# A change to a kernel

A Trainium2 kernel in raw Bass. Each change is traced through the code before it is run; then its result is given, and at the end why.

## The inputs

The reference program's inputs, by name, type and shape:

~~~text
L0_attn_x: float32 [2, 512, 256]
L0_attn_Wq: float32 [3, 256, 256]
L0_attn_Wk: float32 [3, 256, 256]
L0_attn_Wv: float32 [3, 256, 256]
L0_attn_fc_w: float32 [256, 256]
L0_attn_fc_b: float32 [256]
L0_ffn_W_up: float32 [1024, 256]
L0_ffn_W_gate: float32 [1024, 256]
L0_ffn_W_down: float32 [256, 1024]
L1_attn_W_Q: float32 [16, 256, 128]
L1_attn_W_K: float32 [16, 256, 128]
L1_attn_W_V: float32 [16, 256, 128]
L1_attn_W_O: float32 [16, 128, 256]
L1_attn_b_Q: float32 [16, 128]
L1_attn_b_K: float32 [16, 128]
L1_attn_b_V: float32 [16, 128]
L1_attn_b_O: float32 [256]
L1_ffn_weight: float32 [256, 256]
L1_ffn_bias: float32 [256]
~~~

## The kernel

This version passes the check below. Parts that the changes do not touch are left out, as marked.

~~~python
from contextlib import ExitStack
import concourse.bass as bass
from concourse import mybir
F32 = mybir.dt.float32
F32R = mybir.dt.float32r
BF16 = mybir.dt.bfloat16
ALU = mybir.AluOpType
ACT = mybir.ActivationFunctionType
AX = mybir.AxisListType
RADD = bass.bass_isa.ReduceOp.add
P = 128
D = 256
KD = D // P
HALVES = 2
SEQ = 512
CT = SEQ // P
TILES = HALVES * CT
EPS = 1e-5
H0 = 3
DE = 1024
ECH = DE // P
FFN_STEPS = HALVES * ECH
H1 = 16
DH = 128
PAIRS = H1 // 2
WINDOWS = 2 * H1
QSCALE = float(1.0 / (DH ** 0.5))
MASKED = -1e30
W_COLS = KD * 2 * DH
PACK = 4 * W_COLS + 6
QMAX = 127.0
QMIN = -128.0
ROUND = 1.5 * 2.0 ** 23
def build(nc, x, wq0, wk0, wv0, fcT, fcb, wupT, wgateT, wdownT, pack1, bo1, qw, qb, out):
    ctx = ExitStack()
    with ctx:
        def sb(name, shape, dt=F32, where=ctx):
            return where.enter_context(nc.sbuf_tensor(name, shape, dt))
        def sem(name):
            return ctx.enter_context(nc.semaphore(name))
        X = sb("X", [P, TILES, D])
        XN = sb("XN", [P, CT, D])
# ... lines 43 to 68 left out
        tnhalf = sb("tnhalf", [P, 3])
        gdscale = sb("gdscale", [P, 1])
        stage = sb("stage", [P, PACK])
        W_hi = sb("W_hi", [P, 3, KD, 2 * DH], F32R)
# ... lines 73 to 103 left out
        SIL = sb("SIL", [P, 3, SEQ])
        HID = sb("HID", [P, 3, SEQ])
# ... lines 106 to 110 left out
        K_lo = sb("K_lo", [P, 2, SEQ], F32R)
        V_hi = sb("V_hi", [P, TILES, 2 * DH], F32R)
        V_lo = sb("V_lo", [P, TILES, 2 * DH], F32R)
        PR = sb("PR", [P, CT, SEQ])
        PT_hi = sb("PT_hi", [P, CT, SEQ], F32R)
        PT_lo = sb("PT_lo", [P, CT, SEQ], F32R)
        Z_hi = sb("Z_hi", [P, 2, SEQ], F32R)
# ... lines 118 to 126 left out
        XQ_b = sb("XQ_b", [P, TILES, D], BF16)
        XQT = sb("XQT", [P, TILES, KD, P], BF16)
        OUT = sb("OUT", [P, TILES, D])
        bank = [ctx.enter_context(nc.psum_tensor(f"bank{i}", [P, 512], F32)) for i in range(8)]
        ld_x = [sem(f"ld_x{b}") for b in range(HALVES)]
        ld_qk0 = [sem(f"ld_qk0_{h}") for h in range(H0)]
        ld_v0, ld_bias, ld_qw = sem("ld_v0"), sem("ld_bias"), sem("ld_qw")
        ld_w = [sem(f"ld_w{i}") for i in range(3)]
        ld_pack = sem("ld_pack")
        st_out = sem("st_out")
        table_set = sem("table_set")
        pool_step, consts, masks = sem("pool_step"), sem("consts"), sem("masks")
        ln_stats, ln_aggr, ln_var = sem("ln_stats"), sem("ln_aggr"), sem("ln_var")
        ln_rstd, ln_norm = sem("ln_rstd"), sem("ln_norm")
        xt_psum, xt_hi, xt_lo = sem("xt_psum"), sem("xt_hi"), sem("xt_lo")
        x_biased, x_added = sem("x_biased"), sem("x_added")
        qw_step, qw_diag = sem("qw_step"), sem("qw_diag")
        qw_psum, qw_done = sem("qw_psum"), sem("qw_done")
        pj0_psum, pj0_hi, pj0_done = sem("pj0_psum"), sem("pj0_hi"), sem("pj0_done")
        s0_psum, s0_max, s0_exp = sem("s0_psum"), sem("s0_max"), sem("s0_exp")
        e0_hi, e0_lo, r0 = sem("e0_hi"), sem("e0_lo"), sem("r0")
        o0_psum = sem("o0_psum")
        t_abs, t_sum, t_step, t_neg, t_ready = (sem(n) for n in ("t_abs", "t_sum", "t_step", "t_neg", "t_ready"))
        up_psum, gate_psum, silu_done, prod_done = (sem(n) for n in ("up_psum", "gate_psum", "silu_done", "prod_done"))
        hid_hi, hid_lo, down_done = sem("hid_hi"), sem("hid_lo"), sem("down_done")
        wa_hi, wa_dve, wa_pool = sem("wa_hi"), sem("wa_dve"), sem("wa_pool")
        wb_dve, wb_pool, bv_ready = sem("wb_dve"), sem("wb_pool"), sem("bv_ready")
        pj_psum, pj_hi, pj_lo = sem("pj_psum"), sem("pj_hi"), sem("pj_lo")
        s_psum, s_max, s_exp, s_rec, p_norm = (sem(n) for n in ("s_psum", "s_max", "s_exp", "s_rec", "p_norm"))
        t_psum, pt_hi, t_free = sem("t_psum"), sem("pt_hi"), sem("t_free")
        z_psum, z_hi, z_free = sem("z_psum"), sem("z_hi"), sem("z_free")
        o_psum, o_free = sem("o_psum"), sem("o_free")
        q_absmax, q_scale, q_inv, q_clip, q_round = (
            sem(n) for n in ("q_absmax", "q_scale", "q_inv", "q_clip", "q_round"))
        q_ready, qt_psum, qt_done, y_psum = (sem(n) for n in ("q_ready", "qt_psum", "qt_done", "y_psum"))
        y_scaled, y_weighted = sem("y_scaled"), sem("y_weighted")
        y_product = sem("y_product")
        y_out, y_done = sem("y_out"), sem("y_done")
        block = ctx.enter_context(nc.Block())
        def steps(text):
            return [(step[0], int(step[1])) for step in text.split()]
        EVEN_PE = steps("T0 T1 O0 S0 T2 T3 S1 Q0 S2 O1 A0 K1 S3 V2")
        EVEN_ACT = steps("T0 T1 W2 O0 S0 T2 T3 S1 Q0 S2 O1 A0 K1 S3")
        EVEN_DVE = steps("T0 T1 S0 W2 O0 T2 T3 S1 Q0 S2 O1 A0 K1 S3")
        ODD_PE = steps("T0 T1 S0 Q0 T2 T3 S1 S2 K1 A0 S3 V2")
        ODD_ACT = steps("T0 T1 W2 S0 Q0 T2 T3 S1 S2 K1 A0 S3")
        ODD_DVE = steps("T0 T1 S0 W2 Q0 T2 T3 S1 S2 K1 A0 S3")
        ORDERS = {"pe": (EVEN_PE, ODD_PE), "act": (EVEN_ACT, ODD_ACT), "dve": (EVEN_DVE, ODD_DVE)}
        def window_work(engine, ww, first=False, last=False):
            order = ORDERS[engine][ww % 2]
            if last and ww == 2:
                order = [step for step in order if step[0] != "A"] + (steps("A0") if engine == "pe" else [])
            if last and ww == 3 and engine != "pe":
                order = steps("T0 T1 T2 T3 B0 A0")
            for kind, c in order:
                if first and kind == "O":
                    continue
                if last and ((ww >= 2 and kind in "QKV") or (ww == 3 and kind in "SW")):
                    continue
                yield kind, c
        LN_BANKS = {0: (0, 1), 1: (6, 7), 2: (0, 1), 3: (0, 1), 4: (0, 1), 5: (6, 7)}
        GF_USES = 2 * H0
        def y_use(s, j):
            return GF_USES + (j if s == 0 else 2 + 6 * (s - 1) + CT + j)
        def v_use(s, m):
            return GF_USES + 2 + 6 * s + m
        def pj0_bank(use):
            return bank[3 + use % 3]
        def q_bank(t):
            return bank[3 * (t % 2)][:].bitcast(BF16)
        GROUPS = ((0, CT), (CT, CT + 2), (CT + 2, TILES))
        POOL_TILE = CT - 1
        def z_bank(w):
            return bank[1 if isinstance(w, int) and w == WINDOWS - 1 else 6]
        def out_bank(last, r):
            return bank[5 if last and r == 1 else 7]
        def split_mm(pe, dst, a_hi, a_lo, b_hi, b_lo, first, last, share=False):
            pe.matmul(dst, a_hi, b_hi, start=first, stop=False, skip_group_check=share)
            pe.matmul(dst, a_hi, b_lo, start=False, stop=False, skip_group_check=share)
            return pe.matmul(dst, a_lo, b_hi, start=False, stop=last, skip_group_check=share)
        def half_cols(b, c=0, n=CT):
            return slice(b * SEQ + c * P, b * SEQ + (c + n) * P)
        @block.sync
        def _(sp):
            for h in range(H0):
                sp.dma_start(Wk_sb[:, KD * h:KD * (h + 1), :],
                             wk0[h].rearrange("(k p) e -> p k e", p=P)).then_inc(ld_qk0[h], 16)
                if h == 0:
                    sp.dma_start(X[:, 0:CT, :], x[0].rearrange("(c p) d -> p c d", p=P)).then_inc(ld_x[0], 16)
            sp.dma_start(Wv_sb[:], wv0.rearrange("h (k p) e -> p (h k) e", p=P)).then_inc(ld_v0, 16)
            sp.dma_start(fcT_sb[:], fcT.rearrange("(k p) o -> p k o", p=P)).then_inc(ld_v0, 16)
            sp.dma_start(X[:, CT:TILES, :], x[1].rearrange("(c p) d -> p c d", p=P)).then_inc(ld_x[1], 16)
            for i, w in enumerate((wupT, wgateT)):
                sp.dma_start(wraw[:, i, :].rearrange("p (k e) -> p k e", k=KD),
                             w.rearrange("(k p) e -> p k e", p=P)).then_inc(ld_w[i], 16)
            sp.dma_start(wraw[:, 2, :].rearrange("p (k d) -> p k d", k=ECH),
                         wdownT.rearrange("(k p) d -> p k d", p=P)).then_inc(ld_w[2], 16)
            sp.dma_start(stage[:], pack1[0]).then_inc(ld_pack, 16)
            with sp.Fori(1, PAIRS) as p:
# ... lines 226 to 228 left out
            stores = ((y_done, POOL_TILE, 0, POOL_TILE), (y_done, POOL_TILE + 2, *GROUPS[1]),
                      (y_out, 1, POOL_TILE, CT), (y_done, POOL_TILE + 4, *GROUPS[2]))
            for ready, count, t0, t1 in stores:
                sp.wait_ge(ready, count)
                rows = slice(t0 % CT * P, (t0 % CT + t1 - t0) * P)
                sp.dma_start(out[t0 // CT, rows, :].rearrange("(c p) d -> p c d", p=P),
                             OUT[:, t0:t1, :]).then_inc(st_out, 16)
            sp.wait_ge(st_out, 16 * len(stores))
        @block.tensor
        def _(pe):
            def layernorm_turn(k):
                b = k % 2
                b0, b1 = LN_BANKS[k]
                for c in range(CT):
                    pe.wait_ge(ln_norm, CT * k + c + 1)
                    for j, bk in enumerate((b0, b1)):
                        mm = pe.transpose(bank[bk][:, c * P:(c + 1) * P], XN[:, c, j * P:(j + 1) * P], ident[:])
                mm.then_inc(xt_psum, 1)
            pe.wait_ge(consts, 1)
            for g in range(GF_USES):
                h = g % H0
                pe.wait_ge(*((ld_qk0[h], 32) if g < H0 else (ld_v0, 32)))
                if g == 2:
                    layernorm_turn(0)
# ... lines 253 to 255 left out
                for e in range(KD):
                    for d in range(KD):
                        if g < H0:
                            lhs, rhs = Wq_sb[:, KD * h + d, e * P:(e + 1) * P], Wk_sb[:, KD * h + d, :]
                        else:
                            lhs, rhs = Wv_sb[:, KD * h + d, e * P:(e + 1) * P], fcT_sb[:, d, :]
                        mm = pe.matmul(dst[:, e * D:(e + 1) * D], lhs, rhs, start=(d == 0), stop=(d == KD - 1))
                mm.then_inc(pj0_psum, 1)
            def int8_weights():
                pe.wait_ge(qw_diag, 1)
                for j in range(KD):
                    mm = pe.matmul(bank[6][:, j * P:(j + 1) * P], ones[:], diag[:, j, :], start=True, stop=True)
                mm.then_inc(qw_psum, 1)
                pe.wait_ge(qw_diag, 2)
                turned = bank[7][:].bitcast(BF16)
                for o in range(KD):
                    for d in range(KD):
                        mm = pe.transpose(turned[:, d * D + o * P:d * D + (o + 1) * P],
                                          wq_b[:, o, d * P:(d + 1) * P], ident_b[:])
                mm.then_inc(qw_psum, 1)
            def project_y(s):
                b, h = divmod(s, H0)
                pe.wait_ge(xt_lo, 2 * (b + 1))
                for j in range(KD):
                    use = y_use(s, j)
                    pe.wait_ge(pj0_done, use - 2)
                    for k in range(KD):
                        mm = split_mm(pe, pj0_bank(use)[:], GF_hi[:, h, k, j * P:(j + 1) * P],
                                      GF_lo[:, h, k, j * P:(j + 1) * P], XT_hi[:, k, half_cols(b)],
                                      XT_lo[:, k, half_cols(b)], k == 0, k == KD - 1)
                    mm.then_inc(pj0_psum, 1)
            def scores0(s, m):
                b, h = divmod(s, H0)
                i = CT * s + m
                if i >= 3:
                    pe.wait_ge(s0_exp, i - 2)
                for k in range(KD):
                    mm = split_mm(pe, bank[i % 3][:], XT_hi[:, k, half_cols(b, m, 1)], XT_lo[:, k, half_cols(b, m, 1)],
                                  Y_hi[:, k, :], Y_lo[:, k, :], k == 0, k == KD - 1)
                mm.then_inc(s0_psum, 1)
            def values0(s, m):
                b, h = divmod(s, H0)
                use = v_use(s, m)
                pe.wait_ge(pj0_done, use - 2)
                for k in range(KD):
                    mm = split_mm(pe, pj0_bank(use)[:, 0:D], XT_hi[:, k, half_cols(b, m, 1)],
                                  XT_lo[:, k, half_cols(b, m, 1)], GF_hi[:, H0 + h, k, :], GF_lo[:, H0 + h, k, :],
                                  k == 0, k == KD - 1)
                mm.then_inc(pj0_psum, 1)
            def attend0(s):
                b, h = divmod(s, H0)
                if s == 0:
                    pe.wait_ge(xt_lo, 4)
                elif h == 0:
                    pe.wait_ge(qw_done, 2)
                for m in range(CT):
# ... lines 312 to 322 left out
            for s in range(steps0):
# ... lines 324 to 334 left out
                if s == H0:
                    pe.wait_ge(x_added, CT)
                    int8_weights()
                if s + 1 < steps0:
                    project_y(s + 1)
                else:
                    pe.wait_ge(s0_exp, CT * steps0)
                    layernorm_turn(2)
# ... lines 343 to 357 left out
            def down(q):
                b, e = divmod(q, ECH)
                pe.wait_ge(hid_lo, q + 1)
                if e == 0:
                    pe.wait_ge(x_added, CT * (HALVES + b))
                for c in range(CT):
                    dst = bank[6 + c // 2][:, (c % 2) * D:(c % 2 + 1) * D]
                    pe.matmul(dst, HID_hi[:, q % 3, c * P:(c + 1) * P], T_down[:, e, :],
                              start=(e == 0 and c % 2 == 0), stop=False, skip_group_check=True)
                    mm = pe.matmul(dst, HID_lo[:, q % 3, c * P:(c + 1) * P], T_down[:, e, :],
                                   start=False, stop=(e == ECH - 1), skip_group_check=True)
                mm.then_inc(down_done, 1)
# ... lines 370 to 378 left out
            def project_qk(w, ww, which):
                b, h = divmod(ww % 4, 2)
                use3 = 3 * ww + which
                first_pair = isinstance(w, int) and w < 2
                if not (first_pair and use3 < 2):
                    pe.wait_ge(pj_lo, 3 * w + which - 1)
                for k in range(KD):
                    cols = slice(h * DH, (h + 1) * DH)
                    mm = split_mm(pe, bank[use3 % 2][:], W_hi[:, which, k, cols], W_lo[:, which, k, cols],
                                  XT_hi[:, k, half_cols(b)], XT_lo[:, k, half_cols(b)], k == 0, k == KD - 1)
                mm.then_inc(pj_psum, 1)
            def project_v(w, ww):
                b, part = divmod(ww % 4, 2)
                use3 = 3 * ww + 2
                pe.wait_ge(pj_lo, 3 * w + 1)
                for i in range(2):
                    c = 2 * part + i
                    for k in range(KD):
                        mm = split_mm(pe, bank[use3 % 2][:, i * 2 * DH:(i + 1) * 2 * DH],
                                      XT_hi[:, k, half_cols(b, c, 1)], XT_lo[:, k, half_cols(b, c, 1)],
                                      W_hi[:, 2, k, :], W_lo[:, 2, k, :], k == 0, k == KD - 1)
                mm.then_inc(pj_psum, 1)
            def scores(w, ww, c):
# ... lines 402 to 410 left out
                m0 = max(c - 1, 0) * P
                pe.matmul(dst[:, m0:m0 + 2 * P], ident_r[:], causal[:, P:3 * P] if c == 0 else causal[:, 0:2 * P],
                          start=False, stop=False, skip_group_check=True)
                pe.matmul(dst[:, 0:n], Q_hi[:, slot, cols], K_lo[:, slot, 0:n], start=False, stop=False)
                pe.matmul(dst[:, 0:n], Q_lo[:, slot, cols], K_hi[:, slot, 0:n], start=False,
                          stop=True).then_inc(s_psum, 1)
            def turn(w, c):
                pe.wait_ge(p_norm, 4 * w + c + 1)
                pe.wait_ge(t_free, 4 * w + c + 1)
                for j in range(c + 1):
                    mm = pe.transpose(bank[4 + c % 2][:, j * P:(j + 1) * P], PR[:, c, j * P:(j + 1) * P], ident[:])
                mm.then_inc(t_psum, 1)
            def attend(w, ww, p):
# ... lines 424 to 429 left out
                for j in range(CT):
                    q0 = min(j * P, SEQ - 2 * P)
                    v = (slice(None), CT * b + j, slice(h * DH, (h + 1) * DH))
                    mm = split_mm(pe, z_bank(w)[:, q0:SEQ], V_hi[v], V_lo[v], PT_hi[:, j, q0:SEQ], PT_lo[:, j, q0:SEQ],
                                  j == 0, j == CT - 1, share=True)
                mm.then_inc(z_psum, 1)
# ... lines 436 to 448 left out
            def window(p, ww, first=False, last=False):
                w = 4 * p + ww
                for kind, c in window_work("pe", ww, first, last):
                    if kind == "T":
                        turn(w, c)
                    elif kind == "S":
                        scores(w + 1, ww + 1, c)
                    elif kind == "A":
                        attend(w, ww % 4, p + ww // 4)
                    elif kind == "V":
                        if ww == 2:
                            pe.wait_ge(wa_pool, 2 * p + 4)
                        project_v(w + 2, ww + 2)
                    elif kind == "O":
                        project_out(p, 0 if ww == 2 else 1, c)
                    elif kind in "QK":
                        if ww == 2:
                            pe.wait_ge(wa_dve, 2 * p + 3 + c)
# ... lines 467 to 472 left out
            def int8_linear(g):
# ... lines 474 to 480 left out
                for t in range(*GROUPS[g]):
                    pe.wait_ge(qt_done, t + 1)
                    if t >= 2:
                        pe.wait_ge(*((y_scaled, t - 1) if t - 2 < CT else (y_product, t - 1 - CT)))
                    for k in range(KD):
                        mm = pe.matmul(bank[1 + t % 2][:, 0:D], XQT[:, t, k, :], wqT[:, k, :],
# ... lines 487 to 515 left out
        def _(act):
# ... lines 517 to 522 left out
            def layernorm_hi(k):
                b = k % 2
                act.wait_ge(xt_psum, k + 1)
                for j, bk in enumerate(LN_BANKS[k]):
                    act.copy(XT_hi[:, j, half_cols(b)], bank[bk][:]).then_inc(xt_hi, 1)
            for g in range(GF_USES):
                act.wait_ge(pj0_psum, g + 1)
                act.mul(GF_hi[:, g, :, :].rearrange("p k e -> p (k e)"), pj0_bank(g)[:],
                        1.0 / D ** 0.5 if g < H0 else 1.0 / H0).then_inc(pj0_hi, 1)
                if g == 1:
                    layernorm_hi(0)
            def y_hi(s):
                for j in range(KD):
                    use = y_use(s, j)
                    act.wait_ge(pj0_psum, use + 1)
                    act.copy(Y_hi[:, j, :], pj0_bank(use)[:]).then_inc(pj0_hi, 1)
            y_hi(0)
            for s in range(HALVES * H0):
                def exp0(m):
                    i = CT * s + m
                    act.wait_ge(s0_max, i + 1)
                    if s > 0:
                        act.wait_ge(e0_lo, CT * (s - 1) + m + 1)
                    act.activation(E0[:, m, :], bank[i % 3][:], ACT.Exp, bias=nmax0[:, m:m + 1], scale=1.0,
                                   accum_out=sum0[:, m:m + 1]).then_inc(s0_exp, 1)
                def v_hi(m):
                    use = v_use(s, m)
                    act.wait_ge(pj0_psum, use + 1)
                    act.wait_ge(r0, CT * s + m + 1)
                    act.activation(V0_hi[:, m, :], pj0_bank(use)[:, 0:D], ACT.Copy,
                                   scale=rec0[:, m:m + 1]).then_inc(pj0_hi, 1)
# ... lines 554 to 564 left out
            def silu(q):
                act.wait_ge(up_psum, q + 1)
                if q >= 3:
                    act.wait_ge(prod_done, q - 2)
                act.activation(SIL[:, q % 3, :], bank[2 + q % 2][:], ACT.Silu, scale=tscale[:, 0:1]).then_inc(silu_done, 1)
            def hidden_hi(q):
                act.wait_ge(prod_done, q + 1)
                if q >= 3:
                    act.wait_ge(down_done, q - 2)
                act.copy(HID_hi[:, q % 3, :], HID[:, q % 3, :]).then_inc(hid_hi, 1)
# ... lines 575 to 589 left out
            def project_hi(w, ww, which):
                b, h = divmod(ww % 4, 2)
                use3 = 3 * ww + which
                act.wait_ge(pj_psum, 3 * w + which + 1)
                src = bank[use3 % 2][:]
                if which == 2:
                    t0 = CT * b + 2 * h
                    ins = act.copy(V_hi[:, t0:t0 + 2, :].rearrange("p t e -> p (t e)"), src)
                else:
                    dst = (Q_hi, K_hi)[which][:, ww % 2, :]
                    ins = act.activation(dst, src, ACT.Identity, bias=bqk[:, 2 * which + h:2 * which + h + 1], scale=1.0)
                ins.then_inc(pj_hi, 1)
            def exp1(w, c):
                act.wait_ge(s_max, 4 * w + c + 1)
                act.activation(PR[:, c, 0:(c + 1) * P], bank[2 + c % 2][:, 0:(c + 1) * P], ACT.Exp,
                               bias=nmax1[:, c:c + 1], scale=1.0, accum_out=sum1[:, c:c + 1]).then_inc(s_exp, 1)
            def probs_hi(w, c):
                act.wait_ge(t_psum, 4 * w + c + 1)
                act.copy(PT_hi[:, 0:c + 1, c * P:(c + 1) * P],
                         bank[4 + c % 2][:, 0:(c + 1) * P].rearrange("p (j q) -> p j q", q=P)).then_inc(pt_hi, 1)
            def z_high(w, h):
                act.wait_ge(z_psum, w + 1)
                act.activation(Z_hi[:, h, :], z_bank(w)[:], ACT.Identity, bias=bv[:, h:h + 1], scale=1.0).then_inc(z_hi, 1)
# ... lines 613 to 621 left out
            def window(p, ww, first=False, last=False):
                w = 4 * p + ww
                for kind, c in window_work("act", ww, first, last):
                    if kind == "T":
                        probs_hi(w, c)
                    elif kind == "S":
                        exp1(w + 1, c)
                    elif kind == "A":
                        if ww % 4 == 0:
                            act.wait_ge(bv_ready, p + ww // 4 + 1)
                        z_high(w, ww % 2)
                    elif kind == "B":
                        z_high(w - 1, 0)
                    elif kind in "QK":
                        if ww == 2:
                            act.wait_ge(wa_dve, 2 * p + 3 + c)
                        project_hi(w + 2, ww + 2, c)
                    elif kind == "W":
                        if first:
                            layernorm_hi(5)
                        project_hi(w + 1, ww + 1, c)
            def quantised(g):
                act.wait_ge(q_round, g + 1)
                for t in range(*GROUPS[g]):
                    act.activation(XQ_b[:, t, :], XQ2[:, t % CT, :], ACT.Copy, bias=-ROUND, scale=1.0).then_inc(q_ready, 1)
            def int8_turned(g):
                for t in range(*GROUPS[g]):
                    act.wait_ge(qt_psum, t + 1)
                    act.copy(XQT[:, t, :, :].rearrange("p k n -> p (k n)"), q_bank(t)[:, 0:D]).then_inc(qt_done, 1)
            def scale_tokens():
                act.wait_ge(q_scale, 1)
                for t in range(CT):
                    act.wait_ge(y_psum, t + 1)
                    act.activation(OUT[:, t, :], bank[1 + t % 2][:, 0:D], ACT.Copy,
                                   scale=xs[:, t:t + 1]).then_inc(y_scaled, 1)
# ... lines 657 to 668 left out
        def _(pool):
# ... lines 670 to 682 left out
            def rstd(k, c0=0, c1=CT):
                pool.wait_ge(ln_var, k + 1 + (c0 > 0))
                pool.tensor_tensor(ln_rs[:, c0:c1], ln_ve[:, c0:c1], neg_half[:, c0:c1], ALU.pow).then_inc(ln_rstd, 1)
            def add_bias(k, bias, c0=0, c1=CT):
                b = k % 2
                pool.wait_ge(ln_norm, CT * k + c1)
                for c in range(c0, c1):
                    t = CT * b + c
                    pool.tensor_tensor(X[:, t, :], X[:, t, :], bias[:], ALU.add).then_inc(x_biased, 1)
            rstd(0)
            pool.wait_ge(ld_bias, 48)
# ... lines 694 to 696 left out
            for s in range(HALVES * H0):
                for m in range(CT):
                    pool.wait_ge(e0_hi, CT * s + m + 1)
                    pool.tensor_tensor(E0_lo[:, m, :], E0[:, m, :], E0_hi[:, m, :], ALU.subtract).then_inc(e0_lo, 1)
                    if s == H0 + 1 and m == 1:
                        rstd(2)
# ... lines 703 to 705 left out
            def split_a(p, i):
                pool.wait_ge(wa_hi, 3 * p + i + 1)
                pool.tensor_tensor(W_lo[:, i, :, :].rearrange("p k e -> p (k e)"),
                                   stage[:, i * W_COLS:(i + 1) * W_COLS],
                                   W_hi[:, i, :, :].rearrange("p k e -> p (k e)"), ALU.subtract).then_inc(wa_pool, 1)
            def split_b(p):
                pool.wait_ge(wb_dve, p + 1)
                pool.tensor_tensor(WO_lo[:].rearrange("p h o -> p (h o)"), stage[:, 3 * W_COLS:4 * W_COLS],
                                   WO_hi[:].rearrange("p h o -> p (h o)"), ALU.subtract).then_inc(wb_pool, 1)
            for q in range(FFN_STEPS):
                pool.wait_ge(hid_hi, q + 1)
                if q >= 3:
                    pool.wait_ge(down_done, q - 2)
                pool.tensor_tensor(HID_lo[:, q % 3, :], HID[:, q % 3, :], HID_hi[:, q % 3, :],
                                   ALU.subtract).then_inc(hid_lo, 1)
                if q == 1:
                    rstd(3)
# ... lines 723 to 728 left out
            def normalise(w, part):
                pool.wait_ge(s_rec, 2 * w + part + 1)
                if part == 0:
                    pool.tensor_tensor(PR[:, 0, 0:P], PR[:, 0, 0:P], rec1[:, 0:1].to_broadcast([P, P]),
                                       ALU.mult).then_inc(p_norm, 1)
                    for c in range(1, CT - 1):
                        pool.tensor_scalar(PR[:, c, 0:(c + 1) * P], PR[:, c, 0:(c + 1) * P], rec1[:, c:c + 1], 1.0,
                                           ALU.mult, ALU.mult).then_inc(p_norm, 1)
                else:
                    pool.tensor_tensor(PR[:, CT - 1, 0:P], PR[:, CT - 1, 0:P],
                                       rec1[:, CT - 1:CT].to_broadcast([P, P]), ALU.mult)
# ... lines 740 to 777 left out
        def _(dve):
            def ln_statistics(k, c0=0, c1=CT):
                b = k % 2
                for c in range(c0, c1):
                    dve.bn_stats(ln_st[:, c, :], X[:, CT * b + c, :]).then_inc(ln_stats, 1)
            def ln_variance(k, c0=0, c1=CT):
                dve.wait_ge(ln_stats, CT * k + c1)
                for c in range(c0, c1):
                    dve.bn_aggr(ln_mv[:, c, :], ln_st[:, c, :]).then_inc(ln_aggr, 1)
                dve.wait_ge(ln_aggr, CT * k + c1)
                dve.tensor_scalar(ln_ve[:, c0:c1], ln_mv[:, c0:c1, 1], EPS, None, ALU.add).then_inc(ln_var, 1)
            def ln_normalise(k, c0=0, c1=CT, part=0):
                b = k % 2
                dve.wait_ge(ln_rstd, k + 1 + part)
                for c in range(c0, c1):
                    dve.tensor_scalar(XN[:, c, :], X[:, CT * b + c, :], ln_mv[:, c, 0:1], ln_rs[:, c:c + 1],
                                      ALU.subtract, ALU.mult).then_inc(ln_norm, 1)
            def layernorm(k):
                ln_statistics(k)
                ln_variance(k)
                ln_normalise(k)
            def layernorm_lo(k, signals=(xt_lo, xt_lo)):
                b = k % 2
                for j, bk in enumerate(LN_BANKS[k]):
                    dve.wait_ge(xt_hi, 2 * k + j + 1)
                    dve.tensor_tensor(XT_lo[:, j, half_cols(b)], bank[bk][:], XT_hi[:, j, half_cols(b)],
                                      ALU.subtract).then_inc(signals[j], 1)
            dve.wait_ge(ld_x[0], 16)
            layernorm(0)
            def int8_weights(step):
                if step == 0:
                    dve.wait_ge(ld_qw, 16)
                    dve.tensor_reduce(qam[:], qw_sb[:], AX.X, ALU.max, apply_absolute_value=True).then_inc(qw_step, 1)
                elif step == 1:
                    dve.wait_ge(qw_step, 1)
                    dve.tensor_scalar(qws[:], qam[:], 1e-8, 1.0 / QMAX, ALU.max, ALU.mult).then_inc(qw_step, 1)
                    dve.wait_ge(qw_step, 2)
                    dve.reciprocal(qinv[:], qws[:]).then_inc(qw_step, 1)
                    for k in range(KD):
                        last = dve.tensor_scalar(diag[:, k, :], ident[:], qws[:, k:k + 1], None, ALU.mult)
                    last.then_inc(qw_diag, 1)
                elif step == 2:
                    dve.wait_ge(qw_step, 3)
                    for k in range(KD):
                        dve.tensor_scalar(qw_sb[:, k, :], qw_sb[:, k, :], qinv[:, k:k + 1], QMAX, ALU.mult,
                                          ALU.min).then_inc(qw_step, 1)
                elif step == 3:
                    dve.wait_ge(qw_step, 5)
                    dve.tensor_scalar(qw_sb[:], qw_sb[:], QMIN, ROUND, ALU.max, ALU.add).then_inc(qw_step, 1)
                    dve.wait_ge(qw_step, 6)
                    dve.tensor_scalar(wq_b[:], qw_sb[:], ROUND, None, ALU.subtract).then_inc(qw_diag, 1)
                else:
                    dve.wait_ge(qw_psum, 1)
                    dve.tensor_copy(ws_bc[:], bank[6][:, 0:D]).then_inc(qw_done, 1)
                    dve.wait_ge(qw_psum, 2)
                    dve.tensor_copy(wqT[:].rearrange("p k o -> p (k o)"),
                                    bank[7][:].bitcast(BF16)[:, 0:KD * D]).then_inc(qw_done, 1)
            dve.wait_ge(consts, 1)
            for g in range(GF_USES):
                dve.wait_ge(pj0_hi, g + 1)
                dve.scalar_tensor_tensor(GF_lo[:, g, :, :].rearrange("p k e -> p (k e)"), pj0_bank(g)[:],
                                         1.0 / D ** 0.5 if g < H0 else 1.0 / H0,
                                         GF_hi[:, g, :, :].rearrange("p k e -> p (k e)"),
                                         ALU.mult, ALU.subtract).then_inc(pj0_done, 1)
                if g == 1:
                    layernorm_lo(0)
# ... lines 844 to 851 left out
            def y_low(s):
                for j in range(KD):
                    use = y_use(s, j)
                    acts[0] += 1
                    dve.wait_ge(pj0_hi, acts[0])
                    dve.tensor_tensor(Y_lo[:, j, :], pj0_bank(use)[:], Y_hi[:, j, :],
                                      ALU.subtract).then_inc(pj0_done, 1)
            def max0(s, m):
                i = CT * s + m
                dve.wait_ge(s0_psum, i + 1)
                dve.tensor_reduce(nmax0[:, m:m + 1], bank[i % 3][:], AX.X, ALU.max, negate=True).then_inc(s0_max, 1)
            def after_exp0(s, m):
                i = CT * s + m
                dve.wait_ge(s0_exp, i + 1)
                dve.reciprocal(rec0[:, m:m + 1], sum0[:, m:m + 1]).then_inc(r0, 1)
                dve.tensor_copy(E0_hi[:, m, :], E0[:, m, :]).then_inc(e0_hi, 1)
            def v_low(s, m):
                use = v_use(s, m)
                acts[0] += 1
                dve.wait_ge(pj0_hi, acts[0])
                dve.scalar_tensor_tensor(V0_lo[:, m, :], pj0_bank(use)[:, 0:D], rec0[:, m:m + 1], V0_hi[:, m, :],
                                         ALU.mult, ALU.subtract).then_inc(pj0_done, 1)
            def ternary_abs(i):
                dve.wait_ge(ld_w[i], 16)
                dve.tensor_reduce(w_abs[:, i:i + 1], wraw[:, i, :], AX.X, ALU.add,
                                  apply_absolute_value=True).then_inc(t_abs, 1)
            def ternary_scales():
                dve.wait_ge(t_sum, 1)
                dve.tensor_scalar(tscale[:], w_sum[:], 1.0 / (DE * D), 1e-8, ALU.mult, ALU.add).then_inc(t_step, 1)
                dve.wait_ge(t_step, 1)
                dve.tensor_scalar(thalf[:], tscale[:], 0.5, None, ALU.mult)
                dve.tensor_scalar(tnhalf[:], tscale[:], -0.5, None, ALU.mult)
                dve.tensor_scalar(gdscale[:], tscale[:, 1:2], tscale[:, 2:3], None, ALU.mult).then_inc(t_step, 1)
            def ternary(i, dst):
                dve.wait_ge(t_step, 2)
                if i > 0:
                    dve.wait_ge(t_ready, i)
                dve.tensor_scalar(tneg[:], wraw[:, i, :], tnhalf[:, i:i + 1], None, ALU.is_lt).then_inc(t_neg, 1)
                dve.wait_ge(t_neg, i + 1)
                dve.scalar_tensor_tensor(dst, wraw[:, i, :], thalf[:, i:i + 1], tneg[:], ALU.is_gt,
                                         ALU.subtract).then_inc(t_ready, 1)
            def add_half(b, stage_no, psum_of, scalar=None):
                for c in range(CT):
                    t = CT * b + c
                    dve.wait_ge(x_biased, CT * (b + 1)) if stage_no == 0 else None
                    src = bank[6 + c // 2][:, (c % 2) * D:(c % 2 + 1) * D]
                    if scalar is None:
                        dve.tensor_tensor(X[:, t, :], src, X[:, t, :], ALU.add).then_inc(x_added, 1)
                    else:
                        dve.scalar_tensor_tensor(X[:, t, :], src, scalar, X[:, t, :], ALU.mult,
                                                 ALU.add).then_inc(x_added, 1)
                dve.wait_ge(x_added, CT * (HALVES * stage_no + b + 1))
            T_up2 = T_up[:].rearrange("p k e -> p (k e)")
            T_gate2 = T_gate[:].rearrange("p k e -> p (k e)")
            T_down2 = T_down[:].rearrange("p k e -> p (k e)")
            extra = {0: [lambda: ternary_abs(0), lambda: int8_weights(0), lambda: int8_weights(1)],
                     1: [lambda: ternary_abs(1), lambda: ternary_abs(2), lambda: int8_weights(2),
                         lambda: int8_weights(3)],
                     2: [ternary_scales, lambda: ternary(0, T_up2)],
                     3: [lambda: ternary(1, T_gate2)],
                     4: [lambda: ternary(2, T_down2)]}
            y_low(0)
            for s in range(HALVES * H0):
                for m in range(CT):
                    max0(s, m)
                    if m == CT - 1:
                        v_low(s, 0)
                    if m >= 1:
                        after_exp0(s, m - 1)
                    if m == CT - 1:
                        v_low(s, 1)
                    if s == H0 + 1 and m == 0:
                        ln_statistics(2)
                    if s == H0 + 1 and m == 1:
                        ln_variance(2)
                after_exp0(s, CT - 1)
                for m in range(2, CT):
                    v_low(s, m)
                if s == 0:
                    layernorm_lo(1)
                if s == H0:
                    int8_weights(4)
                if s == H0 + 1:
                    dve.wait_ge(xt_psum, 2)
                    ln_normalise(2)
                if s + 1 < HALVES * H0:
                    y_low(s + 1)
                for f in extra.get(s, []):
                    f()
                if s == H0 - 1:
                    dve.wait_ge(o0_psum, 1)
                    add_half(0, 0, None)
            def load_a(p, part):
                raw = stage[:, part * W_COLS:(part + 1) * W_COLS]
                high = W_hi[:, part, :, :].rearrange("p k e -> p (k e)")
                low = W_lo[:, part, :, :].rearrange("p k e -> p (k e)")
                b0 = 4 * W_COLS + 2 * part
                if part == 0:
                    dve.wait_ge(ld_pack, 16 * p + 16)
                    dve.tensor_scalar(high, raw, QSCALE, None, ALU.mult).then_inc(wa_hi, 1)
                    dve.tensor_scalar(bqk[:, 0:2], stage[:, b0:b0 + 2], QSCALE, None, ALU.mult)
                    dve.wait_ge(wa_hi, 3 * p + 1)
                    dve.scalar_tensor_tensor(low, raw, QSCALE, high, ALU.mult, ALU.subtract).then_inc(wa_dve, 1)
                elif part == 1:
                    dve.tensor_copy(high, raw).then_inc(wa_hi, 1)
                    dve.tensor_copy(bqk[:, 2:4], stage[:, b0:b0 + 2]).then_inc(wa_dve, 1)
                else:
                    dve.tensor_copy(high, raw).then_inc(wa_hi, 1)
            def load_bv(p):
                dve.wait_ge(ld_pack, 16 * p + 16)
                dve.tensor_copy(bv[:], stage[:, 4 * W_COLS + 4:4 * W_COLS + 6]).then_inc(bv_ready, 1)
            def load_b(p):
                dve.tensor_copy(WO_hi[:].rearrange("p h o -> p (h o)"),
                                stage[:, 3 * W_COLS:4 * W_COLS]).then_inc(wb_dve, 1)
            layernorm_lo(2)
            dve.wait_ge(o0_psum, 2)
            add_half(1, 0, None)
            for q in range(FFN_STEPS):
                dve.wait_ge(gate_psum, q + 1)
                dve.wait_ge(silu_done, q + 1)
                if q >= 3:
                    dve.wait_ge(hid_lo, q - 2)
                dve.tensor_tensor(HID[:, q % 3, :], bank[4 + q % 2][:], SIL[:, q % 3, :],
                                  ALU.mult).then_inc(prod_done, 1)
                if q == ECH - 2:
                    layernorm_lo(3)
                if q == 0:
                    ln_statistics(3)
                if q == 1:
                    ln_variance(3)
                if q == 2:
                    dve.wait_ge(xt_psum, 3)
                    ln_normalise(3)
                if q in (3, 4, 5):
                    load_a(0, q - 3)
                if q == ECH + 1:
                    dve.wait_ge(down_done, ECH)
                    add_half(0, 1, None, gdscale[:, 0:1])
                if q == ECH + 2:
                    ln_statistics(4)
                if q == ECH + 3:
                    ln_variance(4)
                if q == ECH + 4:
                    dve.wait_ge(xt_psum, 4)
                    ln_normalise(4)
                if q == FFN_STEPS - 2:
                    layernorm_lo(4)
            dve.memset(PT_hi[:, CT - 1, 2 * P:3 * P].bitcast(F32), 0.0).then_inc(t_free, 1)
            dve.memset(PT_lo[:, CT - 1, 2 * P:3 * P].bitcast(F32), 0.0).then_inc(t_free, 1)
            def project_lo(w, ww, which):
                b, h = divmod(ww % 4, 2)
                use3 = 3 * ww + which
                dve.wait_ge(pj_hi, 3 * w + which + 1)
                src = bank[use3 % 2][:]
                if which == 2:
                    t0 = CT * b + 2 * h
                    flat = lambda t: t[:, t0:t0 + 2, :].rearrange("p t e -> p (t e)")
                    ins = dve.tensor_tensor(flat(V_lo), src, flat(V_hi), ALU.subtract)
                else:
                    hi, lo = ((Q_hi, Q_lo), (K_hi, K_lo))[which]
                    ins = dve.scalar_tensor_tensor(lo[:, ww % 2, :], src, bqk[:, 2 * which + h:2 * which + h + 1],
                                                   hi[:, ww % 2, :], ALU.add, ALU.subtract)
                ins.then_inc(pj_lo, 1)
            def max1(w, c):
                dve.wait_ge(s_psum, 4 * w + c + 1)
                dve.tensor_reduce(nmax1[:, c:c + 1], bank[2 + c % 2][:, 0:(c + 1) * P], AX.X, ALU.max,
                                  negate=True).then_inc(s_max, 1)
            def recip1(w, part):
                c0, c1 = ((0, CT - 1), (CT - 1, CT))[part]
                dve.wait_ge(s_exp, 4 * w + c1)
                dve.reciprocal(rec1[:, c0:c1], sum1[:, c0:c1]).then_inc(s_rec, 1)
            def probs_lo(w, c):
                dve.wait_ge(pt_hi, 4 * w + c + 1)
                dve.tensor_tensor(PT_lo[:, 0:c + 1, c * P:(c + 1) * P],
                                  bank[4 + c % 2][:, 0:(c + 1) * P].rearrange("p (j q) -> p j q", q=P),
                                  PT_hi[:, 0:c + 1, c * P:(c + 1) * P], ALU.subtract).then_inc(t_free, 1)
            def z_low(w, h):
                dve.wait_ge(z_hi, w + 1)
                dve.scalar_tensor_tensor(Z_lo[:, h, :], z_bank(w)[:], bv[:, h:h + 1], Z_hi[:, h, :], ALU.add,
                                         ALU.subtract).then_inc(z_free, 1)
            def add_out(p, b, r, last=False):
                dve.wait_ge(o_psum, 4 * p + 2 * b + r + 1)
                rows = X[:, CT * b + 2 * r:CT * b + 2 * r + 2, :].rearrange("p t d -> p (t d)")
                dve.tensor_tensor(rows, out_bank(last, r)[:], rows, ALU.add).then_inc(o_free, 1)
            project_lo(0, 0, 0)
            project_lo(0, 0, 1)
            dve.wait_ge(down_done, FFN_STEPS)
            add_half(1, 1, None, gdscale[:, 0:1])
            max1(0, 0)
            max1(0, 1)
            project_lo(0, 0, 2)
            ln_statistics(5)
            ln_variance(5)
            project_lo(1, 1, 0)
            max1(0, 2)
            dve.wait_ge(xt_psum, 5)
            ln_normalise(5)
            project_lo(1, 1, 1)
            recip1(0, 0)
            max1(0, 3)
            recip1(0, 1)
            def window(p, ww, first=False, last=False):
                w = 4 * p + ww
                for kind, c in window_work("dve", ww, first, last):
                    if kind == "T":
                        probs_lo(w, c)
                    elif kind == "S":
                        max1(w + 1, c)
                        if first and c == 1:
                            load_bv(0)
                            load_b(0)
                        if c == CT - 2 and ww == 1 and not last:
                            dve.wait_ge(pj_lo, 12 * p + 10)
                            load_a(p + 1, 0)
                        if c == CT - 2 and ww % 2 == 1:
                            recip1(w + 1, 0)
                        if last and ww == 2 and c == CT - 1:
                            dve.wait_ge(o_free, 4 * PAIRS - 2)
                            ln_statistics(6, 0, 2)
                        if c == CT - 1:
                            recip1(w + 1, 1)
                    elif kind == "A":
                        if ww % 4 == 0:
                            dve.wait_ge(bv_ready, p + ww // 4 + 1)
                        z_low(w, ww % 2)
                    elif kind == "B":
                        z_low(w - 1, 0)
                    elif kind == "O":
                        add_out(p, 0 if ww == 2 else 1, c)
                        if ww == 4 and c == 1:
                            dve.wait_ge(z_free, 4 * p + 5)
                            load_bv(p + 1)
                            load_b(p + 1)
                    elif kind in "QK":
                        project_lo(w + 2, ww + 2, c)
                        if kind == "K" and ww == 1 and not last:
                            dve.wait_ge(pj_lo, 12 * p + 11)
                            load_a(p + 1, 1)
                    elif kind == "W":
                        if first:
                            layernorm_lo(5, (z_free, o_free))
                        project_lo(w + 1, ww + 1, c)
                        if ww == 2 and not last:
                            load_a(p + 1, 2)
                    if ww % 2 == 0 and ((kind == "O" and c == 1) if not (first or last) else
                                        (kind == "S" and c == CT - 2)):
                        recip1(w + 1, 0)
# ... lines 1099 to 1105 left out
            def token_absmax(g):
                t0, t1 = GROUPS[g]
                dve.wait_ge(ln_norm, CT * 6 + t1)
                dve.tensor_reduce(xam[:, t0:t1], XN[:, t0 % CT:t0 % CT + t1 - t0, :], AX.X, ALU.max,
                                  apply_absolute_value=True).then_inc(q_absmax, 1)
            def token_scale(g):
                t0, t1 = GROUPS[g]
                dve.wait_ge(q_absmax, g + 1)
                dve.tensor_scalar(xs[:, t0:t1], xam[:, t0:t1], 1.0 / QMAX, 1e-12, ALU.mult, ALU.max).then_inc(q_scale, 1)
            def token_inverse(g):
                t0, t1 = GROUPS[g]
                dve.wait_ge(q_scale, g + 1)
                dve.reciprocal(xinv[:, t0:t1], xs[:, t0:t1]).then_inc(q_inv, 1)
            def clip_above(g):
                dve.wait_ge(q_inv, g + 1)
                if g == 1:
                    dve.wait_ge(q_round, 1)
                for t in range(*GROUPS[g]):
                    c = t % CT
                    last = dve.tensor_scalar(XQ1[:, c, :], XN[:, c, :], xinv[:, t:t + 1], QMAX, ALU.mult, ALU.min)
                last.then_inc(q_clip, 1)
            def clip_below(g):
                t0, t1 = GROUPS[g]
                c = slice(t0 % CT, t0 % CT + t1 - t0)
                dve.wait_ge(q_clip, g + 1)
                if g == 1:
                    dve.wait_ge(q_ready, CT)
                dve.tensor_scalar(XQ2[:, c, :], XQ1[:, c, :], QMIN, ROUND, ALU.max, ALU.add).then_inc(q_round, 1)
            def dequantise(g):
                for t in range(*GROUPS[g]):
                    dve.wait_ge(y_psum, t + 1)
                    dve.scalar_tensor_tensor(OUT[:, t, :], bank[1 + t % 2][:, 0:D], xs[:, t:t + 1], ws_bc[:],
                                             ALU.mult, ALU.mult).then_inc(y_product, 1)
            def finish(g):
                for t in range(*GROUPS[g]):
                    if t == POOL_TILE:
                        continue
                    dve.wait_ge(*((y_weighted, t + 1) if t < CT else (y_product, t + 1 - CT)))
                    dve.wait_ge(x_biased, 2 * TILES + t + 1)
                    dve.tensor_tensor(OUT[:, t, :], OUT[:, t, :], X[:, t, :], ALU.add).then_inc(y_done, 1)
            window(0, 0, first=True)
            dve.wait_ge(x_biased, 2 * TILES)
            with dve.Fori(0, PAIRS - 1) as p:
                for ww in range(1, 5):
# ... lines 1150 to 1181 left out
def kernel(**inputs):
# ... lines 1183 to 1185 left out
    def arr(name):
        return np.ascontiguousarray(inputs[name])
    def by_pair(w):
        w = w.reshape(PAIRS, 2, KD, P, DH).transpose(0, 3, 2, 1, 4)
        return w.reshape(PAIRS, P, W_COLS)
    wo = arr("L1_attn_W_O").reshape(PAIRS, 2, DH, D).transpose(0, 2, 1, 3).reshape(PAIRS, P, W_COLS)
    biases = [arr(f"L1_attn_b_{n}").reshape(PAIRS, 2, DH).transpose(0, 2, 1) for n in "QKV"]
    pack = np.concatenate([by_pair(arr(f"L1_attn_W_{n}")) for n in "QKV"] + [wo] + biases, axis=2)
    arrays = {
        "x": arr("L0_attn_x"),
# ... lines 1196 to 1204 left out
    aps = [nc.dram_tensor(n, a.shape, mybir.dt.from_np(a.dtype), kind="ExternalInput").ap() for n, a in arrays.items()]
    out = nc.dram_tensor("out", (HALVES, SEQ, D), F32, kind="ExternalOutput").ap()
# ... lines 1207 to 1209 left out
~~~

## The check

Each version is built for the chip and then run in the instruction-level simulator with its race detector on. The run must end, and the outputs must be finite and agree with the reference within bounds. A version can fail by a data race, a semaphore race, a deadlock, NaN or inf, wrong values, a read of memory that it has not written, or a refusal by the build. The simulator fills memory that was never written with NaN and refuses most reads of bytes that still belong to an earlier tile.

## Change 1, to the kernel above

~~~diff
--- before.py
+++ after.py
@@ -165,7 +165,7 @@
         block = ctx.enter_context(nc.Block())
         def steps(text):
             return [(step[0], int(step[1])) for step in text.split()]
-        EVEN_PE = steps("T0 T1 O0 S0 T2 T3 S1 Q0 S2 O1 A0 K1 S3 V2")
+        EVEN_PE = steps("T0 T1 S0 O0 T2 T3 S1 Q0 S2 A0 K1 S3 V2 O1")
         EVEN_ACT = steps("T0 T1 W2 O0 S0 T2 T3 S1 Q0 S2 O1 A0 K1 S3")
         EVEN_DVE = steps("T0 T1 S0 W2 O0 T2 T3 S1 Q0 S2 O1 A0 K1 S3")
         ODD_PE = steps("T0 T1 S0 Q0 T2 T3 S1 S2 K1 A0 S3 V2")
~~~

### Trace

1. The diff has one hunk and one line. `EVEN_PE` goes from `T0 T1 O0 S0 ... S2 O1 A0 K1 S3 V2` to `T0 T1 S0 O0 ... S2 A0 K1 S3 V2 O1`. `EVEN_ACT` and `EVEN_DVE` keep their order. Two moves follow: S0 ahead of O0 (bank 2 against bank 7), and O1 behind A0, K1, S3, V2 (Z_hi, Z_lo, WO, bank 7, `o_psum`).

2. S0 before O0. `scores(w+1, ww+1, 0)` writes bank 2, last used by S2 of the previous window. On DVE, S0 already precedes W2 and O0, so `max1(w+1, 0)` is met earlier. Q and K of window w+1 were projected in window w-1, whose `project_lo` calls come earlier on DVE. ACT does W2 then S0; V2 for w+1 was issued by PE at the end of window w-1. Can O0 now be starved? S0 needs nothing that DVE does at or after O0. The swap closes, as far as the printed parts of `scores` go.

3. First trips. `window(0, 0, first=True)` skips kind "O", so nothing moves there except S0's position among the remaining steps. In the loop, ww=1 and 3 use `ODD_PE`. With p=0, ww=2, w=2, the new PE order is A0 = `attend(2, 2, 0)`, K1, S3, V2, then O1 = `project_out(0, 0, 1)`.

4. Could DVE, standing at O1 in `add_out` on `o_psum >= 2`, block PE before PE's O1? K1 for window 4 waits `pj_lo >= 12`, met by DVE's W2 (window 3, which 2, count 12). V2 waits `pj_lo >= 13`, met by DVE's Q0. Both precede DVE's O1. S3 reuses bank 3 after S1, whose max and exp precede O1 and A0 on their engines. Those printed waits close.

5. Another wait: at ww=2 V2 waits `wa_pool >= 2p+4`. It needs `load_a(p+1, 2)`, done in DVE's W2, then Pool's `split_a`. DVE issues `recip1(w+1, 0)` only after O1 in a middle even window; if Pool ran `normalise(w+1, 0)` ahead of that `split_a`, a cycle would form. Pool's window body is left out, so this stays open and carries no verdict.

6. What did O1 before A0 protect? `Z_hi` is `[P, 2, SEQ]`: one slot per head, not per window. `project_out` is left out, but the pair's output projection at ww=2 covers half b=0, whose Z came from windows 4p and 4p+1, slots 0 and 1. `z_high(w, ww % 2)` at w=2 writes `Z_hi[:, 0, :]`, all 512 columns, replacing window 0's values, which O1 (r=1) still needs.

7. Which wait orders that write after O1's read? ACT runs `act.wait_ge(z_psum, w + 1)`, here 3. `attend` ends with `mm.then_inc(z_psum, 1)`. In the old order O1's matmuls stood before A0's on PE, and the Trainium skill's tensor engine page states that MATMULs start and complete in program order, so `z_psum = 3` implied O1 had read. Now `z_psum = 3` arrives before K1, S3, V2 and O1.

8. Does another wait save it? The `bv_ready` wait applies only when `ww % 4 == 0`, so not at ww=2. ACT's window has no branch for "O". ACT's earlier Q0 and S2 waits come from PE and DVE work before O1. Nothing printed on ACT orders it after O1. Thus ACT may overwrite `Z_hi[:, 0, :]` while or before PE reads it. `Z_lo` is safe: DVE does O1, waiting `o_psum`, before its A0.

9. ww=4, w=4p+4: ACT waits `bv_ready >= p+2`, raised by `load_bv(p+1)` after DVE's O1, which waited for PE's O1. That trip is ordered. The last ww=2 takes "A" out of every engine's order and puts A0 at PE's end, after O1, so that window is ordered too. The unguarded trips are ww=2 for p=0 to 6.

10. Ranking: the unordered access to `Z_hi` slot 0 follows from printed lines in the first loop iteration, provided PE reaches O1. It would also spoil values, since K1, S3 and V2 give ACT ample time, but the race detector should name it first. The cycle through Pool is possible but rests on omitted lines. The forecast is a data race between ACT's `z_high` and PE's O1.

Verdict before the run: it fails with a data race (chance of passing: 4 in 100).

### Result

The version failed with a data race.

~~~text
RaceCondition: Single-core race (core 0)
READ(Z_hi) without proper synchronization with prior op WRITE(Z_hi) which is Activation instruction #162, but this READ is only synchronized with Activation instructions through #160.
Prior Instruction I-2682 : ACT Activation wait:S[z_psum]>=R[Activation_tmp_2608] out=[dt.float32r@Z_hi_set:[[1024, 128], [1, 512]]] in=[dt.float32@bank6_set:[[512, 128], [1, 512]], dt.float32@bv_set:[[2, 128], [1, 1]], 1, 0] func=ActivationFunctionType.Identity  update:S[z_hi]++1
Current Instruction I-1695 :  PE Matmult wait:S[o_free]>=R[PE_tmp_1456] out=[dt.float32@bank7_set:[[512, 128], [1, 256]]] in=[dt.float32r@WO_hi_set:[[512, 128], [1, 256]], dt.float32r@Z_hi_set+256:[[1024, 128], [1, 128]]] start_tensor_calc=True stop_tensor_calc=False tile_size=(128, 128) tile_position=(0, 0) 
~~~

## Why change 1 failed

Another version passed the same check. Against the failing version (the hunks that bear on the fault; 7 others are left out):

~~~diff
--- before.py
+++ after.py
@@ -165,23 +165,22 @@
         block = ctx.enter_context(nc.Block())
         def steps(text):
             return [(step[0], int(step[1])) for step in text.split()]
-        EVEN_PE = steps("T0 T1 S0 O0 T2 T3 S1 Q0 S2 A0 K1 S3 V2 O1")
+        EVEN_PE = steps("T0 T1 S0 O0 T2 T3 S1 Q0 S2 O1 A0 K1 S3 V2")
         EVEN_ACT = steps("T0 T1 W2 O0 S0 T2 T3 S1 Q0 S2 O1 A0 K1 S3")
         EVEN_DVE = steps("T0 T1 S0 W2 O0 T2 T3 S1 Q0 S2 O1 A0 K1 S3")
         ODD_PE = steps("T0 T1 S0 Q0 T2 T3 S1 S2 K1 A0 S3 V2")
         ODD_ACT = steps("T0 T1 W2 S0 Q0 T2 T3 S1 S2 K1 A0 S3")
         ODD_DVE = steps("T0 T1 S0 W2 Q0 T2 T3 S1 S2 K1 A0 S3")
+        LAST = {"pe": (steps("T0 T1 S0 S1 O0 T2 T3 S2 O1 S3 A0"), steps("T0 T1 T2 T3 A0")),
+                "act": (steps("T0 T1 W2 S0 S1 T2 T3 S2 S3"), steps("T0 T1 T2 T3 B0 A0")),
+                "dve": (steps("T0 T1 S0 S1 W2 O0 T2 T3 S2 O1 S3"), steps("T0 T1 T2 T3 B0 A0"))}
         ORDERS = {"pe": (EVEN_PE, ODD_PE), "act": (EVEN_ACT, ODD_ACT), "dve": (EVEN_DVE, ODD_DVE)}
         def window_work(engine, ww, first=False, last=False):
             order = ORDERS[engine][ww % 2]
-            if last and ww == 2:
-                order = [step for step in order if step[0] != "A"] + (steps("A0") if engine == "pe" else [])
-            if last and ww == 3 and engine != "pe":
-                order = steps("T0 T1 T2 T3 B0 A0")
+            if last and ww >= 2:
+                order = LAST[engine][ww - 2]
             for kind, c in order:
                 if first and kind == "O":
-                    continue
-                if last and ((ww >= 2 and kind in "QKV") or (ww == 3 and kind in "SW")):
                     continue
                 yield kind, c
         LN_BANKS = {0: (0, 1), 1: (6, 7), 2: (0, 1), 3: (0, 1), 4: (0, 1), 5: (6, 7)}
~~~

The fault is a write-after-read hazard on `Z_hi`. The message pairs an ACT Activation writing `Z_hi`, with a wait on `z_psum` and bias from `bv_set`, which is `z_high`, with a PE Matmult reading `Z_hi_set` and `WO_hi_set` into bank 7 behind a wait on `o_free`, likely `project_out`. `Z_hi` has one slot per head, so `z_high(w, ww % 2)` at ww=2 overwrites slot 0, which the first-half O1 still reads.

The deciding rule comes from the code plus the skill's TensorE page. ACT waits only `act.wait_ge(z_psum, w + 1)`, and has no branch for kind "O". In the passing kernel O1's matmuls preceded A0's on PE, and matmuls complete in program order, so `z_psum` from A0 implied O1 had read. The change put O1 after A0, so that count no longer says anything about O1. The message agrees: the write came first in the run, and PE's read is synchronised with ACT only through #160, while the write is #162.

The repair's restored `O1 A0 K1 S3 V2` removes the fault and truly cures it; `LAST` likewise keeps O1 before A0 on PE. The rest of the printed hunk tidies or reorders the last windows; the 7 other hunks are not shown. On a chip engines run independently, so ACT could overwrite Z while O1 reads it, giving wrong sums: harm is real in principle, not run.

The trace in hindsight. The forecast was right, by the real cause. Steps 6 to 8 decided it: one slot per head, the lone `z_psum` wait, and no later ACT wait. Step 3 is false in one clause: with kind "O" skipped, the old and new `EVEN_PE` give the same list, so S0 does not move in `window(0, 0, first=True)` either; the forecast does not rest on it. Recounted: K1's `3 * w + which - 1` with w=4, which=1 gives 12, V2's `3 * w + 1` gives 13, and "z_psum = 3" fits w=2. Step 6 rested on the left-out `project_out` for which Z slots O1 reads; the message confirms that PE reads `Z_hi` with `WO_hi`. Step 5's doubt about Pool is settled by the message: PE had reached O1, which stands behind V2 in the new order, so V2's `wa_pool` wait had been met. The passing version again has O1 before V2, so that ordering question does not arise there. Step 2 leaned on the printed parts of `scores`; the passing version keeps S0 before O0.

To carry over. When a step list for one engine is reordered, check for each buffer reused without its own free semaphore whether another engine's wait on a later step was what implied the earlier read had finished.
